# A change to a kernel

A Trainium2 kernel in raw Bass. Each change is traced through the code before it is run; then its result is given, and at the end why.

## The inputs

From the reference program:

~~~python
kernel_name = 'mk_decoder_preln_d2_seqx_r4_d26e22'
~~~

The reference program's inputs, by name, type and shape:

~~~text
x: float32 [16, 112, 256]
ctx_1024: float32 [16, 375, 256]
mask_BxS2_bf1: bool [16, 375]
L0_attn_norm_w: float32 [256]
L0_attn_norm_b: float32 [256]
L0_attn_W_in: float32 [256, 1024]
L0_attn_conv_w: float32 [512, 4]
L0_attn_conv_b: float32 [512]
L0_attn_x_proj_w: float32 [512, 33]
L0_attn_dt_w: float32 [512]
L0_attn_dt_b: float32 [512]
L0_attn_A_log: float32 [512, 16]
L0_attn_D: float32 [512]
L0_attn_W_out: float32 [512, 256]
L0_xattn_Wq: float32 [256, 256]
L0_xattn_bq: float32 [256]
L0_xattn_Wkv: float32 [256, 512]
L0_xattn_bkv: float32 [512]
L0_xattn_Wo: float32 [256, 256]
L0_xattn_bo: float32 [256]
L0_ffn_gate_w: float32 [64, 256]
L0_ffn_gate_bias: float32 [64]
L0_ffn_Wg: float32 [64, 176, 256]
L0_ffn_Wu: float32 [64, 176, 256]
L0_ffn_Wd: float32 [64, 256, 176]
L0_ffn_Sg: float32 [352, 256]
L0_ffn_Su: float32 [352, 256]
L0_ffn_Sd: float32 [256, 352]
L1_attn_W_hg: float32 [256, 1024]
L1_attn_W_out: float32 [512, 256]
L1_xattn_Wq: float32 [256, 256]
L1_xattn_bq: float32 [256]
L1_xattn_Wk: float32 [256, 256]
L1_xattn_bk: float32 [256]
L1_xattn_Wv: float32 [256, 256]
L1_xattn_bv: float32 [256]
L1_xattn_Wo: float32 [256, 256]
L1_xattn_bo: float32 [256]
L1_ffn_phi_w: float32 [2048, 256]
L1_ffn_phi_b: float32 [2048]
L1_ffn_expert_w: float32 [64, 256, 256]
L1_ffn_expert_b: float32 [64, 256]
~~~

## The kernel

This version passes the check below. Parts that the changes do not touch are left out, as marked.

~~~python
from contextlib import ExitStack, contextmanager
import numpy as np
import concourse.bass as bass
from concourse import mybir
F32 = mybir.dt.float32
I32 = mybir.dt.int32
U8 = mybir.dt.uint8
BF16 = mybir.dt.bfloat16
ALU = mybir.AluOpType
ACT = mybir.ActivationFunctionType
AX = mybir.AxisListType.X
ds = bass.ds
P = 128
B, L, D = 16, 112, 256
T = B * L
DH = D // P
CW = 448
NCH = T // CW
BPC = CW // L
# ... lines 20 to 23 left out
S2, NHEAD, HD, KC = 375, 16, 16, 125
SCALE = 64 ** -0.5
BIG = 3.0e38
E, I, NG, TOPG, TOPK = 64, 176, 8, 4, 8
# ... lines 28 to 31 left out
SI = 2 * I
NF = L // 2
TOPD = 9
NE, PS = 64, 32
NP_ = NE * PS
def chunk(i, size):
    return ds(i * size, size)
# ... lines 39 to 42 left out
class Kit:
# ... lines 44 to 46 left out
    def sem(self, name):
        self.stage_sems.append(self.nc.alloc_semaphore(name=name))
        return self.stage_sems[-1]
# ... lines 50 to 55 left out
    def sems(self, name, n):
        return [self.sem(f"{name}{i}") for i in range(n)]
    def sb(self, ctx, name, shape, dt=F32):
        self.n += 1
        return ctx.enter_context(self.nc.sbuf_tensor(f"{name}_{self.n}", shape, dt))
    def ps(self, ctx, name, shape):
        self.n += 1
        return ctx.enter_context(self.nc.psum_tensor(f"{name}_{self.n}", shape, F32))
# ... lines 64 to 66 left out
    def __init__(self, eng, sem, base=0):
        self.eng, self.sem, self.base, self.n = eng, sem, base, 0
# ... lines 69 to 71 left out
    def wait(self):
        self.eng.wait_ge(self.sem, self.base + self.n)
# ... lines 74 to 90 left out
def after_wait(eng, g):
    eng.sem_inc(g.waits_passed, 1)
def wait(eng, sem, value):
    if not isinstance(value, int) or value > 0:
        eng.wait_ge(sem, value)
# ... lines 96 to 111 left out
class LayerNorm:
    ROWS = P // NCH
# ... lines 114 to 117 left out
        self.spread, self.normed, self.done = k.kept_sem("ln_spread"), k.kept_sem("ln_normed"), k.kept_sem("ln_done")
    def __call__(self, g, src, dst, weight=None, bias=None, prefetch=None):
        k, nc, base, rows = self.k, self.k.nc, NCH * self.calls, self.ROWS
        self.calls += 1
        with ExitStack() as ctx:
# ... lines 123 to 146 left out
            def _(dve):
# ... lines 148 to 153 left out
                for i in range(NCH):
# ... lines 155 to 161 left out
                    for h in range(DH):
                        last = dve.tensor_scalar(dst[:, h, i * CW:(i + 1) * CW], sq[:, i, h], weight[:, h:h + 1], bias[:, h:h + 1], ALU.mult, ALU.add)
# ... lines 164 to 171 left out
def mamba(k, g, ins, norm):
# ... lines 173 to 175 left out
    small_loaded = k.sem("mamba_small_loaded")
    w_in_loaded = k.sem("mamba_w_in_loaded")
    with ExitStack() as ctx:
# ... lines 179 to 187 left out
        with ExitStack() as c1:
# ... lines 189 to 215 left out
            with ExitStack() as c2:
# ... lines 217 to 229 left out
                def _(dve):
                    with loop(dve, NCH) as j:
                        dve.wait_ge(silu_done, DIC * j)
                        taps = Steps(dve, tap_done, DIC * (TAPS - 1) * j)
                        for c in range(DIC):
                            dve.wait_ge(proj_ready, 2 * DIC * j + c + 1)
                            taps.did(dve.tensor_scalar(pre[:, c], xz[:, c, 0:CW], conv_w[:, c, TAPS - 1:TAPS], conv_b[:, c:c + 1], ALU.mult, ALU.add))
                            src = xz[:, c, 0:CW].rearrange("p (b l) -> p b l", l=L)
# ... lines 238 to 259 left out
        with ExitStack() as c3:
# ... lines 261 to 322 left out
            with ExitStack() as c2:
# ... lines 324 to 333 left out
                def load(sp, n, s):
                    sp.dma_start(b_all[:, s], b_dram[ds(n, 1), :].partition_broadcast(P)).then_inc(b_loaded[s], 16)
                    sp.dma_start(c_all[:, s], c_dram[ds(n, 1), :].partition_broadcast(P)).then_inc(c_loaded[s], 16)
                @block.sync
                def _(sp):
                    for s in range(2):
                        load(sp, s, s)
                    with loop(sp, 2 * NST - 2, 2) as n:
                        for s in range(2):
                            sp.wait_ge(out_ready, 2 + DIC * (n + s + 1))
                            after_wait(sp, g)
                            load(sp, n + s + 2, s)
                @block.scalar
                def _(act):
                    for hh in range(2):
                        tok = slice(hh * HW, (hh + 1) * HW)
                        with loop(act, NST, 2) as n:
                            for s in range(2):
                                for c in range(DIC):
                                    act.wait_ge(state_ready, hh * QH + DIC * (n + s) + c + 1)
                                    src = dt[:, c, tok].rearrange("p (b l) -> p b l", l=L)
                                    act.activation(by_batch[c % 2][:, :, 1:], src[:, :, 1:], ACT.Exp, scale=a_neg[:, c, ds(n + s, 1)]).then_inc(decay_ready, 1)
                @block.gpsimd
                def _(pool):
                    for hh in range(2):
                        tok = slice(hh * HW, (hh + 1) * HW)
                        with loop(pool, NST, 2) as n:
                            for s in range(2):
                                pool.wait_ge(b_loaded[s], 8 * NST * hh + 8 * n + 16)
                                for c in range(DIC):
                                    pool.wait_ge(state_ready, hh * QH + DIC * (n + s) + c + 1)
                                    pool.tensor_tensor(fed[:, c % 2], u[:, c, tok], b_all[:, s], ALU.mult).then_inc(input_ready, 1)
                @block.vector
                def _(dve):
# ... lines 368 to 374 left out
                    for hh in range(2):
                        tok = slice(hh * HW, (hh + 1) * HW)
                        with loop(dve, NST, 2) as n:
                            q0 = hh * QH + DIC * n
                            def scan(q):
# ... lines 380 to 382 left out
                                dve.tensor_tensor_scan(state[:, q % 2], decay[:, q % 2], fed[:, q % 2], 0.0, ALU.mult, ALU.add).then_inc(state_ready, 1)
                            def read_out(q):
# ... lines 385 to 388 left out
                                dve.tensor_tensor(read[:, q % 2], state[:, q % 2], c_all[:, q // DIC], ALU.mult).then_inc(out_ready, 1)
# ... lines 390 to 395 left out
                        for c in range(DIC):
                            for w in range(2):
                                part = slice(hh * HW + w * CW, hh * HW + (w + 1) * CW)
                                dve.tensor_tensor(xs[:, c, part], y[:, c, w, 0:CW], gate[:, c, part], ALU.mult).then_inc(y_done, 1)
                @block.tensor
                def _(pe):
                    pe.wait_ge(skip_ready, 1)
                    for hh in range(2):
# ... lines 404 to 417 left out
                        pe.matmul(y[0:1, 0, 0, 510:511], g.ident[:, 0:1], g.ident[:, 0:1], start=True, stop=True, skip_group_check=True).then_inc(y_ready, 1)
        add_projection(k, g, "mamba_wout", ins["mamba_w_out"], xs, DIC)
def add_projection(k, g, name, w_dram, src, kc, bias=None):
    nc = k.nc
    loaded, ready, added = k.sem(f"{name}_loaded"), k.sem(f"{name}_ready"), k.sem(f"{name}_added")
    with ExitStack() as ctx:
# ... lines 424 to 440 left out
        def _(dve):
            with loop(dve, NCH, 2) as j:
                for s in range(2):
                    for m in range(DH):
                        dve.wait_ge(ready, DH * (j + s) + m + 1)
                        x = g.x[:, m, chunk(j + s, CW)]
                        if bias is None:
                            dve.tensor_tensor(x, acc[:, s, m, 0:CW], x, ALU.add).then_inc(added, 1)
                        else:
                            dve.scalar_tensor_tensor(x, acc[:, s, m, 0:CW], bias[:, m:m + 1], x, ALU.add, ALU.add).then_inc(added, 1)
def cross_attention(k, g, ins, norm):
# ... lines 452 to 454 left out
    HALF = HD // 2
    q_dram = k.dram("xattn_q_parts", [PARTS, HD, B, NHEAD, L], BF16)
    k_dram = k.dram("xattn_k_parts", [2, PARTS, HD, NHEAD, S2], BF16)
    with ExitStack() as ctx:
        merged = k.sb(ctx, "xattn_merged", [P, DH, T])
        bias = k.sb(ctx, "xattn_bias", [P, 4 * DH])
        bq, bk, bv, bo = (bias[:, n * DH:(n + 1) * DH] for n in range(4))
        rope = k.sb(ctx, "xattn_rope", [P, 2 * (L + S2)])
        q_cos, q_sin = rope[:, 0:L], rope[:, L:2 * L]
        k_cos, k_sin = rope[:, 2 * L:2 * L + S2], rope[:, 2 * L + S2:]
# ... lines 465 to 475 stand in the diff
        q_ready, q_read, q_whole = k.sem("xattn_q_ready"), k.sem("xattn_q_read"), k.sem("xattn_q_whole")
        q_cast, q_less, q_stored = k.sem("xattn_q_cast"), k.sem("xattn_q_less"), k.sems("xattn_q_stored", 2)
        with ExitStack() as c2:
# ... lines 479 to 484 left out
            def _(sp):
                def store(j, s):
                    for n in range(PARTS):
                        sp.wait_ge(q_cast, PARTS * j + n + 1)
                        for m in range(DH):
                            for b in range(BPC):
                                to = q_dram[n, m * HALF:(m + 1) * HALF, j * BPC + b].rearrange("i h l -> h i l")
                                sp.dma_start(to, part[:, s, n, m, b * L:(b + 1) * L]).then_inc(q_stored[s], 16)
                with nc.allow_non_contiguous_dma(reason="a batch's queries of a head stand together"):
# ... lines 494 to 498 left out
            def _(pe):
                def project(j, s):
                    wait(pe, q_read, j - 1)
                    for m in range(DH):
# ... lines 503 to 509 stand in the diff
            def _(dve):
                def turned(s, to, m, table):
                    src = qp[:, s, m, 0:CW].rearrange("p (b l) -> p b l", l=L)
                    table = table.unsqueeze(1).to_broadcast([P, BPC, L])
                    return dve.scalar_tensor_tensor(turn[:, s, to].rearrange("p (b l) -> p b l", l=L), src, bq[:, m:m + 1], table, ALU.add, ALU.mult)
                def rotate(j, s):
                    dve.wait_ge(q_ready, j + 1)
                    wait(dve, q_cast, PARTS * (j - 1))
                    turned(s, 0, 0, q_cos)
                    turned(s, 1, 0, q_sin)
                    turned(s, 2, 1, q_sin)
                    turned(s, 3, 1, q_cos).then_inc(q_read, 1)
# ... lines 522 to 528 stand in the diff
            def _(act):
                def cast(j, s):
                    act.wait_ge(q_whole, j + 1)
                    wait(act, q_stored[s], 16 * PARTS * DH * BPC * (j // 2))
                    act.activation(part[:, s, 0], q[:, s], ACT.Copy).then_inc(q_cast, 1)
                    for n in range(1, PARTS):
                        act.wait_ge(q_less, (PARTS - 1) * j + n)
                        act.activation(part[:, s, n], q[:, s], ACT.Copy).then_inc(q_cast, 1)
# ... lines 537 to 545 left out
                    lessen(j, j % 2)
        ctx_loaded = k.sems("xattn_ctx_loaded", 2)
        kproj_ready, k_read, k_whole = k.sem("xattn_kproj_ready"), k.sem("xattn_k_read"), k.sem("xattn_k_whole")
        k_cast, k_less, k_stored = k.sem("xattn_k_cast"), k.sem("xattn_k_less"), k.sem("xattn_k_stored")
# ... lines 550 to 559 stand in the diff
            turn = k.sb(c2, "xattn_turn", [P, 4, S2])
            key = k.sb(c2, "xattn_key", [P, DH, S2])
# ... lines 562 to 584 stand in the diff
                    for s in range(2):
                        batch(b + (1 + s), 1 - s)
                for b in range(B - 3, B):
                    batch(b, b % 2)
            def follows(b, n=1):
                return not isinstance(b, int) or b + n < B
            def precedes(b):
                return not isinstance(b, int) or b > 0
            def ahead(b, s, h, step):
                if h < NHEAD:
# ... lines 595 to 607 stand in the diff
                            sp.dma_start(to, part[:, n, m]).then_inc(k_stored, 16)
                def load_stacks(b, s):
                    sp.wait_ge(k_stored, KW * (b + 1))
                    wait(sp, s_ready, NHEAD * (b - 1))
                    at = 0
                    for first, last in K_PARTS:
                        rows = (last - first) * HD
                        sp.dma_start(ks[at:at + rows, s], k_dram[s, first:last].rearrange("n c h t -> (n c) h t")).then_inc(ks_loaded[s], 16)
                        at += rows
                    at = 0
                    for first, last in Q_PARTS:
                        rows = (last - first) * HD
# ... lines 620 to 633 stand in the diff
            def _(pool):
                def split(b):
                    pool.wait_ge(k_read, b + 1)
                    wait(pool, k_cast, PARTS * b)
                    pool.tensor_tensor(key[:, 0], turn[:, 0], turn[:, 2], ALU.subtract)
                    pool.tensor_tensor(key[:, 1], turn[:, 1], turn[:, 3], ALU.add).then_inc(k_whole, 1)
# ... lines 640 to 645 stand in the diff
            @block.tensor
            def _(pe):
                def keys(b, s):
                    pe.wait_ge(ctx_loaded[s], 8 * (b - s) + 16)
                    wait(pe, v_read, b - 1)
                    wait(pe, k_read, b)
                    for m in range(DH):
                        for h in range(DH):
                            mm = pe.matmul(kv_ps[:, m, 0:S2], w_kv[:, h, m * P:(m + 1) * P], context[:, s, h], start=(h == 0), stop=(h == DH - 1))
                    mm.then_inc(kproj_ready, 1)
                def values(b, s):
                    pe.wait_ge(k_read, b + 2 if follows(b) else B)
                    for c in range(CK):
                        for h in range(DH):
                            mm = pe.matmul(kv_ps[0:KC, c // 2, (c % 2) * D:(c % 2 + 1) * D], context[:, s, h, c * KC:(c + 1) * KC], w_kv[:, h, D:], start=(h == 0), stop=(h == DH - 1))
                    mm.then_inc(v_ready, 1)
                def scores(b, s, h):
                    if h == 0:
# ... lines 664 to 699 stand in the diff
                values(0, 0)
                for h in range(4):
                    scores(0, 0, h)
# ... lines 703 to 709 stand in the diff
                    dve.wait_ge(kproj_ready, b + 1)
                    wait(dve, k_whole, b)
                    def turned(to, m, table):
                        return dve.scalar_tensor_tensor(turn[:, to], kv_ps[:, m, 0:S2], bk[:, m:m + 1], table, ALU.add, ALU.mult)
# ... lines 714 to 717 left out
                def bias_scores(b, s, h):
                    if h == 0:
                        dve.tensor_scalar(mask[:, s], keep[:, chunk(b, S2)], -1.0, BIG, ALU.add, ALU.mult).then_inc(mask_ready, 1)
                        dve.wait_ge(mask_ready, b + 1)
# ... lines 722 to 746 stand in the diff
                    rotate_keys(s)
                for h in range(3):
# ... lines 749 to 762 stand in the diff
                        act.wait_ge(k_whole, b + 1)
                        wait(act, k_stored, KW * b)
                    else:
                        act.wait_ge(k_less, (PARTS - 1) * b + n)
# ... lines 767 to 791 stand in the diff
                        if follows(b) and h == 11:
                            copy_values(b + 1, 1 - s)
# ... lines 794 to 803 stand in the diff
    nc = k.nc
    norm(g, g.x, g.xn)
    loaded = k.sem("gru_loaded")
    hidden_ready, gate_ready, z_done, forget_done = k.sem("gru_hidden_ready"), k.sem("gru_gate_ready"), k.sem("gru_z_done"), k.sem("gru_forget_done")
    raised, fed_done, scanned, cleared = k.sem("gru_raised"), k.sem("gru_fed_done"), k.sem("gru_scanned"), k.sem("gru_cleared")
    out_ready, added = k.sem("gru_out_ready"), k.sem("gru_added")
    with ExitStack() as ctx:
# ... lines 811 to 844 left out
        def _(act):
            act.wait_ge(cleared, 1)
            with loop(act, NCH) as j:
                for c in range(DIC):
# ... lines 849 to 851 left out
                    src = gat[:, c % 2, 0:CW].rearrange("p (b l) -> p b l", l=L)
                    dst = forget[:, c].rearrange("p (b l) -> p b l", l=L)
                    act.activation(dst[:, :, 1:], src[:, :, 1:], ACT.Sigmoid, scale=-1.0).then_inc(forget_done, 1)
        @block.vector
        def _(dve):
            dve.memset(forget[:].rearrange("p c (b l) -> p (c b) l", l=L)[:, :, 0:1], 0.0).then_inc(cleared, 1)
            with loop(dve, NCH) as j:
                dve.wait_ge(out_ready, DH * j)
                for c in range(DIC):
# ... lines 861 to 865 left out
                    dve.tensor_tensor(fed[:, c], fed[:, c], z[:, c], ALU.mult).then_inc(fed_done, 1)
                    dve.wait_ge(fed_done, n)
                    dve.wait_ge(forget_done, n)
                    dve.tensor_tensor_scan(state[:, c], forget[:, c], fed[:, c], 0.0, ALU.mult, ALU.add).then_inc(scanned, 1)
# ... lines 870 to 873 left out
def delay_attention(k, g, ins, norm):
# ... lines 875 to 878 left out
    with ExitStack() as ctx:
# ... lines 880 to 882 left out
        merged = k.sb(ctx, "delay_merged", [P, DH, T])
        bias = k.sb(ctx, "delay_bias", [P, 2 * DH])
        dft = k.sb(ctx, "delay_dft", [L, L])
        idft = k.sb(ctx, "delay_idft", [L, L])
        ctx_loaded = k.sems("delay_ctx_loaded", 2)
        staged, proj_ready, v_ready, qk_copied, v_copied = k.sem("delay_staged"), k.sem("delay_proj_ready"), k.sem("delay_v_ready"), k.sem("delay_qk_copied"), k.sem("delay_v_copied")
        dft_ready, kf_copied, crossed, summed = k.sem("delay_dft_ready"), k.sem("delay_kf_copied"), k.sem("delay_crossed"), k.sem("delay_summed")
        with ExitStack() as c2:
# ... lines 891 to 902 left out
            def _(sp):
                def load(b, s):
                    sp.dma_start(xk[:, s], ins["ctxT"][ds(b, 1), :, 0:L].rearrange("b (h p) t -> p (b h) t", p=P)).then_inc(ctx_loaded[s], 16)
# ... lines 906 to 909 left out
                sp.dma_start(bias[:], ins["delay_bias"]).then_inc(w_loaded, 16)
                for s in range(2):
                    load(s, s)
                with loop(sp, B - 2, 2) as b:
                    for s in range(2):
                        sp.wait_ge(v_ready, b + s + 1)
# ... lines 916 to 918 left out
            def _(pool):
                def stage(b, s):
                    pool.tensor_copy(xq[:, s], g.xn[:, :, chunk(b, L)]).then_inc(staged, 1)
# ... lines 922 to 928 left out
            def _(pe):
                pe.wait_ge(w_loaded, 80)
                def project(b, s):
                    pe.wait_ge(qk_copied, b)
                    pe.wait_ge(staged, b + 1 + s)
                    pe.wait_ge(ctx_loaded[s], 8 * b + 16)
# ... lines 935 to 942 left out
                    mm.then_inc(v_ready, 1)
# ... lines 944 to 1030 left out
        with ExitStack() as c2:
# ... lines 1032 to 1042 left out
            def _(dve):
                for b in range(B):
                    dve.wait_ge(shifted, b + 1)
                    for m in range(DH):
                        last = dve.tensor_scalar(merged[:, m, b * L:(b + 1) * L], agg[:, b % 2, m, 0:L][:, ::-1], bias[:, m:m + 1], None, ALU.add)
# ... lines 1048 to 1054 left out
        ps = k.ps(ctx, f"{name}_ps", [P, 2, 512])
# ... lines 1056 to 1078 left out
def soft_experts(k, g, ins, norm):
# ... lines 1080 to 1086 left out
    with ExitStack() as ctx:
# ... lines 1088 to 1093 left out
        with ExitStack() as c1:
# ... lines 1095 to 1106 left out
            staged, lg_ready, biased, maxed, lowered, exped = (k.sem(f"soft_d_{x}") for x in ("staged", "lg_ready", "biased", "maxed", "lowered", "exped"))
            summed, inverted, shared, mixed, cleared, clipped = (k.sem(f"soft_d_{x}") for x in ("summed", "inverted", "shared", "mixed", "cleared", "clipped"))
            stored = k.sems("soft_d_stored", 2)
            GN = HN // PS
            HC = HN // P
            with ExitStack() as c2:
# ... lines 1113 to 1117 left out
                total = k.sb(c2, "soft_total", [P, 2, GN])
# ... lines 1119 to 1170 left out
                def _(dve):
                    dve.memset(zero[:], 0.0).then_inc(cleared, 1)
                    dve.wait_ge(loaded, 16 * (2 + EC))
                    for a in range(2):
# ... lines 1175 to 1184 left out
                        def invert(t, s):
                            n = a * TT + t + 1
                            dve.wait_ge(exped, n)
                            dve.tensor_reduce(total[:, s], groups(power, s), AX, ALU.add).then_inc(summed, 1)
                            dve.wait_ge(summed, n)
                            dve.reciprocal(total[:, s], total[:, s]).then_inc(inverted, 1)
# ... lines 1191 to 1203 left out
        with ExitStack() as c2:
# ... lines 1205 to 1251 left out
            def _(pe):
# ... lines 1253 to 1258 left out
                def product(c, s):
# ... lines 1260 to 1262 left out
                    for n in range(EC):
                        rows = slice(n * PS, (n + 1) * PS)
# ... lines 1265 to 1268 left out
        maxed, lowered, exped, summed, inverted, shared = (k.sem(f"soft_c_{x}") for x in ("maxed", "lowered", "exped", "summed", "inverted", "shared"))
# ... lines 1270 to 1273 left out
        with ExitStack() as c2:
# ... lines 1275 to 1279 left out
            total = k.sb(c2, "soft_total2", [P, 2, PS])
# ... lines 1281 to 1296 left out
            def _(dve):
# ... lines 1298 to 1303 left out
                def invert(t, s):
                    dve.wait_ge(exped, t + 1)
                    dve.tensor_reduce(total[:, s], by_number(power, s), AX, ALU.add).then_inc(summed, 1)
                    dve.wait_ge(summed, t + 1)
                    dve.reciprocal(total[:, s], total[:, s]).then_inc(inverted, 1)
# ... lines 1309 to 1348 left out
def routed_experts(k, g, ins, norm):
# ... lines 1350 to 1355 left out
    with ExitStack() as ctx:
# ... lines 1357 to 1362 left out
        with ExitStack() as c1:
# ... lines 1364 to 1367 left out
            with ExitStack() as c2:
                def sb(name, shape, dt=F32):
                    return k.sb(c2, f"moe_{name}", shape, dt)
                gate_w = sb("gate_w", [P, DH, E])
                gate_b = sb("gate_b", [P, E])
                before = sb("before", [P, P])
# ... lines 1374 to 1390 left out
                total = sb("total", [P, TT])
# ... lines 1392 to 1414 left out
                HT = TT // 2
# ... lines 1416 to 1459 left out
                def _(dve):
# ... lines 1461 to 1487 left out
                    for t in range(TT):
                        last = dve.max(best[:, t], masked[:, t])
                    then(last)
                    for t in range(TT):
                        last = dve.match_replace(marked[:, t], best[:, t], masked[:, t], -BIG)
                    then(last)
                    then(dve.tensor_scalar(chosen[:], marked[:], -BIG, None, ALU.is_equal))
                    for t in range(TT):
                        add = dve.tensor_tensor(cum[:, t + 1], cum[:, t], chosen[:, t], ALU.add)
# ... lines 1497 to 1512 left out
                    for w in range(2):
                        part = slice(w * HT, (w + 1) * HT)
                        last = dve.tensor_tensor(key[:, part], rank_ps[:, w, 0:HT * E].rearrange("p (t e) -> p t e", e=E), base[:].unsqueeze(1).to_broadcast([P, HT, E]), ALU.add)
                    then(last)
                    then(dve.tensor_tensor(key[:], key[:], chosen[:], ALU.mult))
                    for t in range(TT):
                        last = dve.max(key8[:, t], key[:, t])
# ... lines 1520 to 1530 left out
                    for j in range(2):
                        last = dve.tensor_scalar(ended[:, j], ends[:], tile_id[:, j:j + 1], None, ALU.is_le)
# ... lines 1533 to 1537 left out
        with ExitStack() as c2:
            SC = -(-SI // P)
            rows = [min(P, SI - c * P) for c in range(SC)]
# ... lines 1541 to 1593 left out
        RING = 8
# ... lines 1595 to 1600 left out
        with ExitStack() as c2:
# ... lines 1602 to 1640 left out
            def _(pe):
# ... lines 1642 to 1654 left out
                def turn_hidden(t, s):
# ... lines 1656 to 1658 left out
                    pe.transpose(h_ps[0:I2, s % 2, P:2 * P], hid[:, s, P:I], g.ident[:]).then_inc(h_turned, 1)
# ... lines 1660 to 1666 left out
            def _(dve):
                def copy_x(t, s):
                    dve.wait_ge(x_turned, t + 1)
                    wait(dve, up_ready, t - RING + 1)
                    dve.tensor_copy(xT[:, s], x_ps[:, s % 2, 0:D]).then_inc(x_copied, 1)
                def gate(t, s):
                    dve.wait_ge(silu_done, t + 1)
                    wait(dve, h_turned, t - RING + 1)
                    dve.tensor_tensor(hid[:, s], act_g[:, s], up_ps[:, s % 2, I:2 * I], ALU.mult).then_inc(gated, 1)
# ... lines 1676 to 1681 left out
            def _(act):
                def silu(t, s):
                    act.wait_ge(up_ready, t + 1)
                    wait(act, gated, t - RING + 1)
                    act.activation(act_g[:, s], up_ps[:, s % 2, 0:I], ACT.Silu).then_inc(silu_done, 1)
                def copy_hidden(t, s):
                    act.wait_ge(h_turned, t + 1)
                    wait(act, y_ready, t - RING + 1)
                    act.activation(hT[:, s, 0:P], h_ps[:, s % 2, 0:P], ACT.Copy)
                    act.activation(hT[0:I2, s, P:2 * P], h_ps[0:I2, s % 2, P:2 * P], ACT.Copy).then_inc(h_copied, 1)
                def store(t, s):
                    act.wait_ge(y_copied, t + 1)
                    act.dma_start(y_dram[ds(t * P, P), :], y_sb[:, s]).then_inc(y_stored[s], 16)
                pipelined(act, SLOT_TILES, RING, [silu, copy_hidden, store])
                for s in range(RING):
                    act.wait_ge(y_stored[s], SLOT_TILES // RING * 16)
        FR = 4
        staged, fetched, diag_ready = k.sem("moe_f_staged"), k.sems("moe_f_fetched", FR), k.sem("moe_f_diag_ready")
        sum_ready, sum_added = k.sem("moe_f_sum_ready"), k.sem("moe_f_sum_added")
        with ExitStack() as c2:
# ... lines 1702 to 1707 left out
            def _(pool):
                def fetch(t, s):
                    wait(pool, sum_ready, t - FR + 1)
                    pool.tensor_copy(index[:, s].unsqueeze(1), slot[:, ds(t, 1)]).then_inc(staged, 1)
                    pool.wait_ge(staged, t + 1)
                    after_wait(pool, g)
# ... lines 1714 to 1717 left out
            def _(dve):
                def weigh(t, s):
                    wait(dve, sum_ready, t - FR + 1)
                    for n in range(TOPK):
                        last = dve.tensor_scalar(diag[:, s, n], g.ident[:], weight[:, ds(t, 1), n], None, ALU.mult)
                    last.then_inc(diag_ready, 1)
# ... lines 1724 to 1729 left out
            def _(pe):
                def total(t, s):
# ... lines 1732 to 1748 left out
        g.ident = k.sb(outer, "ident", [P, P])
# ... lines 1750 to 1772 left out
def transforms():
# ... lines 1774 to 1776 left out
    there = np.concatenate([np.cos(turn(f_cos)), np.sin(turn(f_sin))], axis=1)
    times = np.where((f_cos == 0) | (f_cos == NF), 1.0, 2.0)
    times = np.concatenate([times, np.full(NF - 1, 2.0)]) / (L * D)
    return there.astype(np.float32), np.ascontiguousarray((there * times).T).astype(np.float32)
def host_layout(a):
    f = {}
    c = np.ascontiguousarray
    f["xT"] = c(a["x"].reshape(T, D).T)
    f["ident"] = np.eye(P, dtype=np.float32)
    f["mamba_small"] = c(np.concatenate([
        a["L0_attn_conv_w"], a["L0_attn_conv_b"][:, None], a["L0_attn_dt_w"][:, None], a["L0_attn_dt_b"][:, None],
        a["L0_attn_D"][:, None], a["L0_attn_A_log"]], axis=1))
    f["mamba_norm"] = c(np.stack([by_partition(a["L0_attn_norm_w"]), by_partition(a["L0_attn_norm_b"])], axis=1))
    f["mamba_w_in"] = c(a["L0_attn_W_in"])
    f["mamba_xp_w"] = c(a["L0_attn_x_proj_w"][:, 1:])
    f["mamba_dt_rep"] = c(np.repeat(a["L0_attn_x_proj_w"][:, 0:1], P, axis=1))
    f["mamba_w_out"] = c(a["L0_attn_W_out"])
    paired = np.arange(D).reshape(NHEAD, HD // 2, 2).transpose(2, 0, 1).reshape(-1)
    w_k, w_v = a["L0_xattn_Wkv"][:, :D], a["L0_xattn_Wkv"][:, D:]
    b_k, b_v = a["L0_xattn_bkv"][:D], a["L0_xattn_bkv"][D:]
    f["xattn_w_q"] = c(a["L0_xattn_Wq"][:, paired])
    f["xattn_w_kv"] = c(np.concatenate([w_k[:, paired], w_v], axis=1))
    f["xattn_w_o"] = c(a["L0_xattn_Wo"])
# ... lines 1800 to 1805 stand in the diff
    f["gru_w_out"] = c(a["L1_attn_W_out"])
    f["delay_w"] = c(np.concatenate([a["L1_xattn_Wq"], a["L1_xattn_Wk"], a["L1_xattn_Wv"]], axis=1))
    f["delay_b_qk"] = c(np.concatenate([a["L1_xattn_bq"], a["L1_xattn_bk"]])[None])
    f["delay_w_o"] = c(a["L1_xattn_Wo"])
    f["delay_bias"] = c(np.concatenate([by_partition(a["L1_xattn_bv"]), by_partition(a["L1_xattn_bo"])], axis=1))
# ... lines 1811 to 1816 left out
    f["moe_before"] = (np.arange(P)[:, None] < np.arange(P)).astype(np.float32)
    f["moe_tri"] = (np.arange(NG)[:, None] > np.arange(NG)).astype(np.float32)
    f["moe_tile_id"] = np.arange(2 * P).reshape(2, P).T.astype(np.float32)
    f["moe_token"] = c(np.arange(T).reshape(TT, P).T.astype(np.int32))
    f["moe_s_up"] = c(np.concatenate([a["L0_ffn_Sg"], a["L0_ffn_Su"]]).T)
    s_down = np.zeros((-(-SI // P) * P, D), np.float32)
    s_down[:SI] = a["L0_ffn_Sd"].T
    f["moe_s_down"] = s_down
    up = np.concatenate([a["L0_ffn_Wg"], a["L0_ffn_Wu"]], axis=1).transpose(0, 2, 1)
    f["moe_w"] = np.zeros((E, P, 4 * I + 2 * D), np.float32)
# ... lines 1827 to 1837 left out
    ins = {name: nc.dram_tensor(name, v.shape, mybir.dt.from_np(v.dtype), kind="ExternalInput").ap() for name, v in arrays.items()}
# ... lines 1839 to 1842 left out
~~~

## The check

Each version is built for the chip and then run in the instruction-level simulator with its race detector on. The run must end, and the outputs must be finite and agree with the reference within bounds. A version can fail by a data race, a semaphore race, a deadlock, NaN or inf, wrong values, a read of memory that it has not written, or a refusal by the build. The simulator fills memory that was never written with NaN and refuses most reads of bytes that still belong to an earlier tile. The race detector takes semaphore waits and drains, with what follows from them, as order. Queue order serves between TensorE's matmuls and transposes, except in the row-tile case below; on another engine it does not order a compute instruction's write after an earlier compute instruction's read, whatever the distance. It also counts as data races, when nothing orders them, two engines on one PSUM bank and 32-partition quadrant, reads included; two matmuls from different row tiles of one tiling mode into one bank and quadrant; and two Pool instructions in which different Q7 cores both read or both write the same 16 partitions, the cores being counted from each operand's start partition. A wait on an engine's compute instruction covers its earlier compute instructions. Most reads of SBUF or PSUM bytes last written under another tensor's name are refused, padding included.

## Change 1, to the kernel above

~~~diff
--- before.py
+++ after.py
@@ -465,11 +465,13 @@
         w_q = k.sb(ctx, "xattn_w_q", [P, DH, D])
         w_kv = k.sb(ctx, "xattn_w_kv", [P, DH, 2 * D])
         keep = k.sb(ctx, "xattn_keep", [L, B * S2], U8)
+        own_rows = k.sb(ctx, "xattn_own_rows", [NHEAD, D])
         small_loaded, kv_loaded = k.sem("xattn_small_loaded"), k.sem("xattn_kv_loaded")
         def prefetch(sp):
             sp.dma_start(w_q[:], ins["xattn_w_q"].rearrange("(h p) n -> p h n", p=P)).then_inc(small_loaded, 16)
             sp.dma_start(bias[:], ins["xattn_bias"]).then_inc(small_loaded, 16)
             sp.dma_start(rope[:], ins["xattn_rope"]).then_inc(small_loaded, 16)
+            sp.dma_start(own_rows[:], ins["xattn_own_rows"]).then_inc(small_loaded, 16)
             sp.dma_start(w_kv[:], ins["xattn_w_kv"].rearrange("(h p) n -> p h n", p=P)).then_inc(kv_loaded, 16)
             sp.dma_start(keep[:], ins["xattn_keep"].partition_broadcast(L)).then_inc(kv_loaded, 16)
         norm(g, g.x, g.xn, prefetch=prefetch)
@@ -503,7 +505,7 @@
                         for h in range(DH):
                             mm = pe.matmul(qp[:, s, m, 0:CW], w_q[:, h, m * P:(m + 1) * P], g.xn[:, h, chunk(j, CW)], start=(h == 0), stop=(h == DH - 1))
                     mm.then_inc(q_ready, 1)
-                pe.wait_ge(small_loaded, 48)
+                pe.wait_ge(small_loaded, 64)
                 for j in range(NCH):
                     project(j, j % 2)
             @block.vector
@@ -522,7 +524,7 @@
                     dve.wait_ge(q_read, j + 1)
                     dve.tensor_tensor(q[:, s, 0], turn[:, s, 0], turn[:, s, 2], ALU.subtract)
                     dve.tensor_tensor(q[:, s, 1], turn[:, s, 1], turn[:, s, 3], ALU.add).then_inc(q_whole, 1)
-                dve.wait_ge(small_loaded, 48)
+                dve.wait_ge(small_loaded, 64)
                 for j in range(NCH):
                     rotate(j, j % 2)
             @block.scalar
@@ -550,10 +552,14 @@
         ks_loaded, qs_loaded = k.sems("xattn_ks_loaded", 2), k.sems("xattn_qs_loaded", 2)
         v_ready, v_read, mask_ready = k.sem("xattn_v_ready"), k.sem("xattn_v_read"), k.sem("xattn_mask_ready")
         s_ready, biased, p_ready, t_ready = k.sem("xattn_s_ready"), k.sem("xattn_biased"), k.sem("xattn_p_ready"), k.sem("xattn_t_ready")
-        pt_ready, pv_done = k.sems("xattn_pt_ready", 2), k.sem("xattn_pv_done")
-        inverted, o_normed, o_turned, o_stored = k.sem("xattn_inverted"), k.sem("xattn_o_normed"), k.sem("xattn_o_turned"), k.sem("xattn_o_stored")
+        pt_ready, pv_done, v_cleared = k.sems("xattn_pt_ready", 2), k.sem("xattn_pv_done"), k.sem("xattn_v_cleared")
+        inverted, r_turned, r_copied, r_ready = k.sem("xattn_inverted"), k.sem("xattn_r_turned"), k.sem("xattn_r_copied"), k.sem("xattn_r_ready")
+        r_spread = k.sem("xattn_r_spread")
+        o_scaled, o_stored = k.sem("xattn_o_scaled"), k.sem("xattn_o_stored")
         CK = S2 // KC
-        RING = 4
+        RING, PT_RING = 4, 8
+        QUAD = 4
+        QUADS = NHEAD // QUAD
         KW, KL, QL = 16 * PARTS * DH, 16 * len(K_PARTS), 16 * len(Q_PARTS)
         with ExitStack() as c2:
             context = k.sb(c2, "xattn_context", [P, 2, DH, S2])
@@ -562,23 +568,29 @@
             part = k.sb(c2, "xattn_part", [P, PARTS, DH, S2], BF16)
             ks = k.sb(c2, "xattn_ks", [P, 2, NHEAD, S2], BF16)
             qs = k.sb(c2, "xattn_qs", [P, 2, NHEAD, L], BF16)
-            v = k.sb(c2, "xattn_v", [KC, 2, CK, D])
+            v = k.sb(c2, "xattn_v", [KC, 2, CK, NHEAD, 2 * HD])
             mask = k.sb(c2, "xattn_mask", [L, 2, S2])
             sm = k.sb(c2, "xattn_sm", [L, RING, S2])
             least = k.sb(c2, "xattn_least", [L, 2, NHEAD])
             prob = k.sb(c2, "xattn_prob", [L, RING, S2])
             total = k.sb(c2, "xattn_total", [L, 2, NHEAD])
-            pt = k.sb(c2, "xattn_pt", [KC, RING, CK, L])
-            o_sb = k.sb(c2, "xattn_o_sb", [L, 2, D])
+            pt = k.sb(c2, "xattn_pt", [KC, PT_RING, CK, L])
+            recip = k.sb(c2, "xattn_recip", [NHEAD, L])
+            spread = k.sb(c2, "xattn_spread", [P, DH * L])
+            o_sb = k.sb(c2, "xattn_o_sb", [P, 2, DH * L])
             kv_ps = k.ps(c2, "xattn_kv_ps", [P, 2, 512])
             s_ps = k.ps(c2, "xattn_s_ps", [P, 2, 512])
             pt_ps = k.ps(c2, "xattn_pt_ps", [P, 2, 512])
-            o_ps = k.ps(c2, "xattn_o_ps", [P, 2, 512])
+            o_ps = k.ps(c2, "xattn_o_ps", [P, 512])
+            r_ps = k.ps(c2, "xattn_r_ps", [P, 512])
             block = c2.enter_context(nc.Block())
             def turned_probs(n):
                 return pt_ps[0:KC, n % 2, 0:CK * L].rearrange("p (c l) -> p c l", l=L)
-            def sums_turned(s):
-                return o_ps[:, s, D:D + DH * L].rearrange("p (h l) -> p h l", h=DH)
+            def head(n):
+                return n // (2 * QUAD) * 2 * QUAD + n % QUAD * 2 + n // QUAD % 2
+            def sums(s, m=None):
+                return o_ps[:, s * DH * L:(s + 1) * DH * L] if m is None else o_ps[:, (s * DH + m) * L:(s * DH + m + 1) * L]
+            recip_ps = r_ps[0:NHEAD, DH * L:(DH + 1) * L]
             def batches(eng, batch):
                 batch(0, 0)
                 with loop(eng, B - 4, 2) as b:
@@ -595,13 +607,14 @@
                     step(b, s, h)
                 elif follows(b):
                     step(b + 1, 1 - s, h - NHEAD)
+            def load_context(queue, b, s):
+                queue.dma_start(context[:, s], ins["ctxT"][ds(b, 1)].rearrange("b (h p) t -> p (b h) t", p=P)).then_inc(ctx_loaded[s], 16)
             @block.sync
             def _(sp):
-                def load_context(b, s):
-                    sp.dma_start(context[:, s], ins["ctxT"][ds(b, 1)].rearrange("b (h p) t -> p (b h) t", p=P)).then_inc(ctx_loaded[s], 16)
                 def store_parts(b, s):
                     wait(sp, ks_loaded[s], KL // 2 * (b - s))
                     sp.wait_ge(k_cast, PARTS * (b + 1))
+                    after_wait(sp, g)
                     for n in range(PARTS):
                         for m in range(DH):
                             to = k_dram[s, n, m * HALF:(m + 1) * HALF].rearrange("i h t -> h i t")
@@ -620,14 +633,12 @@
                         sp.dma_start(qs[at:at + rows, s], q_dram[first:last, :, ds(b, 1)].rearrange("n c b h l -> (n c) (b h) l")).then_inc(qs_loaded[s], 16)
                         at += rows
                 for s in range(2):
-                    load_context(s, s)
+                    load_context(sp, s, s)
                 for s in range(2):
                     store_parts(s, s)
                     load_stacks(s, s)
                 with loop(sp, B - 2, 2) as b:
                     for s in range(2):
-                        sp.wait_ge(v_ready, b + s + 1)
-                        load_context(b + s + 2, s)
                         store_parts(b + s + 2, s)
                         load_stacks(b + s + 2, s)
             @block.gpsimd
@@ -640,6 +651,7 @@
                     for n in range(PARTS - 1):
                         pool.wait_ge(k_cast, PARTS * b + n + 1)
                         pool.tensor_tensor(key[:], key[:], part[:, n], ALU.subtract).then_inc(k_less, 1)
+                pool.memset(v[:], 0.0).then_inc(v_cleared, 1)
                 split(0)
                 with loop(pool, B - 1) as b:
                     split(b + 1)
@@ -664,36 +676,48 @@
                         pe.wait_ge(ks_loaded[s], KL // 2 * (b - s) + KL)
                         pe.wait_ge(qs_loaded[s], QL // 2 * (b - s) + QL)
                     wait(pe, biased, NHEAD * b + h - 1)
-                    pe.matmul(s_ps[0:L, h % 2, 0:S2], qs[:, s, h], ks[:, s, h], start=True, stop=True).then_inc(s_ready, 1)
+                    pe.matmul(s_ps[0:L, h % 2, 0:S2], qs[:, s, head(h)], ks[:, s, head(h)], start=True, stop=True).then_inc(s_ready, 1)
                 def turn_probs(b, s, h):
                     pe.wait_ge(p_ready, NHEAD * b + h + 1)
                     wait(pe, pt_ready[h % 2], NHEAD // 2 * b + h // 2)
                     for c in range(CK):
                         mm = pe.transpose(turned_probs(h)[:, c], prob[:, h % RING, c * KC:(c + 1) * KC], g.ident[0:L, 0:L])
                     mm.then_inc(t_ready, 1)
-                def weigh(b, s, h):
-                    if h == 0:
+                def weigh(b, s, r):
+                    if r == 0:
                         pe.wait_ge(v_read, b + 1)
-                    pe.wait_ge(pt_ready[h % 2], NHEAD // 2 * b + h // 2 + 1)
+                    for half in range(2):
+                        pe.wait_ge(pt_ready[half], NHEAD // 2 * b + QUAD // 2 * (r + 1))
                     for c in range(CK):
-                        mm = pe.matmul(o_ps[0:L, s, h * HD:(h + 1) * HD], pt[:, h % RING, c], v[:, s, c, h * HD:(h + 1) * HD], start=(c == 0), stop=(c == CK - 1))
+                        for i in range(QUAD):
+                            n = r * QUAD + i
+                            rows = slice(i * 2 * HD, (i + 1) * 2 * HD)
+                            mm = pe.matmul(sums(s, r // 2)[rows], v[:, s, c, head(n)], pt[:, n % PT_RING, c], start=(r % 2 == 0 and c == 0), stop=(r % 2 == 1 and c == CK - 1),
+                                           tile_position=(0, i * 2 * HD), skip_group_check=True)
                     mm.then_inc(pv_done, 1)
-                def turn_sums(b, s):
-                    pe.wait_ge(o_normed, b + 1)
+                def turn_recip(b, s):
+                    pe.wait_ge(inverted, b + 1)
+                    wait(pe, o_scaled, b)
+                    pe.transpose(recip_ps, total[:, s], g.ident[0:L, 0:L]).then_inc(r_turned, 1)
+                def spread_recip(b):
+                    pe.wait_ge(r_copied, b + 1)
                     for m in range(DH):
-                        mm = pe.transpose(sums_turned(s)[:, m], o_sb[:, s, m * P:(m + 1) * P], g.ident[0:L, 0:L])
-                    mm.then_inc(o_turned, 1)
+                        mm = pe.matmul(r_ps[:, m * L:(m + 1) * L], own_rows[:, m * P:(m + 1) * P], recip[:], start=True, stop=True)
+                    mm.then_inc(r_ready, 1)
                 def batch(b, s):
                     for h in range(NHEAD):
                         ahead(b, s, h + 4, scores)
                         ahead(b, s, h + 2, turn_probs)
-                        weigh(b, s, h)
+                        if h % QUAD == QUAD - 1:
+                            weigh(b, s, h // QUAD)
                         if follows(b, 2) and h == 2:
                             keys(b + 2, s)
                         if follows(b) and h == 8:
                             values(b + 1, 1 - s)
-                        if h == 4 and precedes(b):
-                            turn_sums(b - 1, 1 - s)
+                        if h == 2 and precedes(b):
+                            turn_recip(b - 1, 1 - s)
+                        if h == 5 and precedes(b):
+                            spread_recip(b - 1)
                 pe.wait_ge(kv_loaded, 32)
                 for s in range(2):
                     keys(s, s)
@@ -703,7 +727,8 @@
                 for h in range(2):
                     turn_probs(0, 0, h)
                 batches(pe, batch)
-                turn_sums(B - 1, 1)
+                turn_recip(B - 1, 1)
+                spread_recip(B - 1)
             @block.vector
             def _(dve):
                 def rotate_keys(b):
@@ -722,25 +747,27 @@
                     wait(dve, p_ready, NHEAD * b + h + 1 - RING)
                     dve.wait_ge(s_ready, NHEAD * b + h + 1)
                     after_wait(dve, g)
-                    dve.tensor_tensor_reduce(sm[:, h % RING], s_ps[0:L, h % 2, 0:S2], mask[:, s], -SCALE, BIG, ALU.add, ALU.min, least[:, s, h:h + 1]).then_inc(biased, 1)
+                    dve.tensor_tensor_reduce(sm[:, h % RING], s_ps[0:L, h % 2, 0:S2], mask[:, s], -SCALE, BIG, ALU.add, ALU.min, least[:, s, head(h):head(h) + 1]).then_inc(biased, 1)
                 def copy_probs(b, s, h):
-                    wait(dve, pv_done, NHEAD * b + h + 1 - RING)
+                    wait(dve, pv_done, QUADS * b + h // QUAD + 1 - PT_RING // QUAD)
                     dve.wait_ge(t_ready, NHEAD * b + h + 1)
-                    dve.tensor_copy(pt[:, h % RING], turned_probs(h)).then_inc(pt_ready[0], 1)
-                def norm_sums(b, s):
+                    dve.tensor_copy(pt[:, h % PT_RING], turned_probs(h)).then_inc(pt_ready[0], 1)
+                def invert(b, s):
                     dve.wait_ge(p_ready, NHEAD * (b + 1))
                     dve.reciprocal(total[:, s], total[:, s]).then_inc(inverted, 1)
-                    dve.wait_ge(inverted, b + 1)
-                    dve.wait_ge(pv_done, NHEAD * (b + 1))
-                    dve.tensor_tensor(o_sb[:, s].rearrange("p (n d) -> p n d", d=HD), o_ps[0:L, s, 0:D].rearrange("p (n d) -> p n d", d=HD),
-                                      total[:, s].unsqueeze(2).to_broadcast([L, NHEAD, HD]), ALU.mult).then_inc(o_normed, 1)
+                def scale_sums(b, s):
+                    dve.wait_ge(pv_done, QUADS * (b + 1))
+                    dve.wait_ge(r_spread, b + 1)
+                    dve.tensor_tensor(o_sb[:, s], sums(s), spread[:], ALU.mult).then_inc(o_scaled, 1)
                 def batch(b, s):
                     for h in range(NHEAD):
                         ahead(b, s, h + 3, bias_scores)
                         if h % 2 == 1:
                             ahead(b, s, h + 1, copy_probs)
                         if h == 1 and precedes(b):
-                            norm_sums(b - 1, 1 - s)
+                            invert(b - 1, 1 - s)
+                        if h == 7 and precedes(b):
+                            scale_sums(b - 1, 1 - s)
                         if follows(b, 2) and h == 4:
                             rotate_keys(b + 2)
                 for s in range(2):
@@ -749,14 +776,20 @@
                     bias_scores(0, 0, h)
                 copy_probs(0, 0, 0)
                 batches(dve, batch)
-                norm_sums(B - 1, 1)
+                invert(B - 1, 1)
+                scale_sums(B - 1, 1)
             @block.scalar
             def _(act):
                 def copy_values(b, s):
-                    wait(act, pv_done, NHEAD * (b - 1))
+                    wait(act, pv_done, QUADS * (b - 1))
                     act.wait_ge(v_ready, b + 1)
+                    if follows(b, 2):
+                        load_context(act, b + 2, s)
                     for c in range(CK):
-                        last = act.activation(v[:, s, c], kv_ps[0:KC, c // 2, (c % 2) * D:(c % 2 + 1) * D], ACT.Copy)
+                        to = v[:, s, c].rearrange("p (n e) d -> p n e d", e=2)
+                        src = kv_ps[0:KC, c // 2, (c % 2) * D:(c % 2 + 1) * D].rearrange("p (n e d) -> p n e d", e=2, d=HD)
+                        for e in range(2):
+                            last = act.activation(to[:, :, e, e * HD:(e + 1) * HD], src[:, :, e], ACT.Copy)
                     last.then_inc(v_read, 1)
                 def cast_keys(b, n):
                     if n == 0:
@@ -767,25 +800,35 @@
                     act.activation(part[:, n], key[:], ACT.Copy).then_inc(k_cast, 1)
                 def exponentiate(b, s, h):
                     if h == 0:
-                        wait(act, o_normed, b - 1)
+                        wait(act, r_turned, b - 1)
                     wait(act, t_ready, NHEAD * b + h + 1 - RING)
                     act.wait_ge(biased, NHEAD * b + h + 1)
-                    act.activation(prob[:, h % RING], sm[:, h % RING], ACT.Exp, bias=least[:, s, h:h + 1], scale=-1.0, accum_out=total[:, s, h:h + 1]).then_inc(p_ready, 1)
+                    act.activation(prob[:, h % RING], sm[:, h % RING], ACT.Exp, bias=least[:, s, head(h):head(h) + 1], scale=-1.0, accum_out=total[:, s, head(h):head(h) + 1]).then_inc(p_ready, 1)
                 def copy_probs(b, s, h):
-                    wait(act, pv_done, NHEAD * b + h + 1 - RING)
+                    wait(act, pv_done, QUADS * b + h // QUAD + 1 - PT_RING // QUAD)
                     act.wait_ge(t_ready, NHEAD * b + h + 1)
-                    act.activation(pt[:, h % RING], turned_probs(h), ACT.Copy).then_inc(pt_ready[1], 1)
+                    act.activation(pt[:, h % PT_RING], turned_probs(h), ACT.Copy).then_inc(pt_ready[1], 1)
+                def copy_recip(b):
+                    act.wait_ge(r_turned, b + 1)
+                    act.activation(recip[:], recip_ps, ACT.Copy).then_inc(r_copied, 1)
+                def copy_spread(b):
+                    act.wait_ge(r_ready, b + 1)
+                    act.activation(spread[:], r_ps[:, 0:DH * L], ACT.Copy).then_inc(r_spread, 1)
                 def store_sums(b, s):
-                    act.wait_ge(o_turned, b + 1)
+                    act.wait_ge(o_scaled, b + 1)
                     for m in range(DH):
-                        last = act.activation(merged[:, m, chunk(b, L)], sums_turned(s)[:, m], ACT.Identity, bias=bv[:, m:m + 1])
+                        last = act.activation(merged[:, m, chunk(b, L)], o_sb[:, s, m * L:(m + 1) * L], ACT.Identity, bias=bv[:, m:m + 1])
                     last.then_inc(o_stored, 1)
                 def batch(b, s):
                     for h in range(NHEAD):
                         ahead(b, s, h + 3, exponentiate)
                         if h % 2 == 0:
                             ahead(b, s, h + 1, copy_probs)
-                        if h == 5 and precedes(b):
+                        if h == 3 and precedes(b):
+                            copy_recip(b - 1)
+                        if h == 6 and precedes(b):
+                            copy_spread(b - 1)
+                        if h == 9 and precedes(b):
                             store_sums(b - 1, 1 - s)
                         if follows(b, 2) and h in (7, 10, 13):
                             cast_keys(b + 2, (h - 7) // 3)
@@ -794,10 +837,13 @@
                 for s in range(2):
                     for n in range(PARTS):
                         cast_keys(s, n)
+                act.wait_ge(v_cleared, 1)
                 copy_values(0, 0)
                 for h in range(3):
                     exponentiate(0, 0, h)
                 batches(act, batch)
+                copy_recip(B - 1)
+                copy_spread(B - 1)
                 store_sums(B - 1, 1)
         add_projection(k, g, "xattn_wo", ins["xattn_w_o"], merged, DH, bo)
 def min_gru(k, g, ins, norm):
@@ -1800,6 +1846,7 @@
     f["xattn_bias"] = c(np.concatenate([by_partition(v) for v in (
         a["L0_xattn_bq"][paired], b_k[paired], b_v, a["L0_xattn_bo"])], axis=1))
     f["xattn_rope"] = c(np.concatenate([*rotary(L), *rotary(S2)], axis=1))
+    f["xattn_own_rows"] = (np.arange(NHEAD)[:, None] == np.arange(D) // HD).astype(np.float32)
     f["xattn_keep"] = c(a["mask_BxS2_bf1"]).reshape(B * S2).view(np.uint8)
     f["ctxT"] = c(a["ctx_1024"].transpose(0, 2, 1))
     f["gru_w"] = c(a["L1_attn_W_hg"])
~~~

### Trace

1. The hunks, in order.
- New SBUF `own_rows` [16, 256], a fourth load on `small_loaded`; waits 48 become 64.
- New semaphores `v_cleared`, `r_turned`, `r_copied`, `r_ready`, `r_spread`, `o_scaled`; PT_RING 8, QUAD 4, QUADS 4.
- `v` doubles to [125, 2, 3, 16, 32]; `pt` has 8 slots; new `recip`, `spread`; `o_ps` becomes one bank [128, 512]; new bank `r_ps`; `head`, `sums`, `recip_ps`.
- `load_context` in the loop moves from SP to ACT; `after_wait` is added in `store_parts`.
- Pool memsets `v`.
- PE: `scores` uses `head(h)`; `weigh` works per quad; `turn_recip` (h=2), `spread_recip` (h=5).
- DVE: `invert` (h=1), `scale_sums` (h=7).
- ACT: `copy_values` writes half-blocks; `copy_recip` (h=3), `copy_spread` (h=6), `store_sums` (h=9).
- The host builds `own_rows`.

2. Loads and space. Four DMAs of 16 give 64, and both waits take the full count. `own_rows` is read by PE in the later block, after PE's wait for 64. PSUM: kv 2 + s 2 + pt 2 + o 1 + r 1 = 8 banks, which fits. SBUF grows by about 6 KiB for `v`, 5.25 KiB for `pt` and under 3 KiB for the rest; the total cannot be formed from the printed lines.

3. Values. head(0..7) = 0,2,4,6,1,3,5,7 and head(8..15) = 8,10,12,14,9,11,13,15. At r=0, rows 32i..32i+31 of `sums(s, 0)` receive head 2i, whose values sit in columns 0:16 of its block (e=0) with zeros in 16:32. At r=1 head 2i+1 adds with values in 16:32. Partition p of half m therefore holds channel 128m+p, of head (128m+p)//16, which matches `own_rows`. `total` is indexed by `head(h)`, so `recip` row n is head n. The zeros come from the memset, and `act.wait_ge(v_cleared, 1)` precedes `copy_values(0, 0)`; PE reads `v` after `v_read`. The layout is consistent.

4. Written-bits. `start=(r % 2 == 0 and c == 0)` fires once per quadrant i at r=0 and r=2. The Trainium skill, PSUM — Partial Sum Buffer, states that such a matmul clears the bits, not the data, of the whole bank on the quadrants it writes. At r=2 the m=0 group (r=0,1) is already closed, and the next batch starts after r=3 closed. No open group loses its bits, so the sums hold.

5. The `pt` ring. `copy_probs(b, h)` waits `pv_done` ≥ 4b + h//4 − 1. For h=8, b=0 this is 1: quad 0, the reader of slot 0, is done. For h=0, b=1 it is 3: quad 2 of batch 0, heads 8 to 11, slots 0 to 3. `weigh` waits each `pt_ready` ≥ 8b + 2(r+1), two even and two odd heads per quad. Both directions close.

6. Context on ACT. `copy_values(b)` waits `v_ready` ≥ b+1, so `values(b)` and the earlier `keys(b)` have read `context[:, s]` before load b+2 overwrites it. `keys(b+2)` waits 8(b+2−s)+16: for b=0, 32, the second load on slot 0. One DMA per semaphore is in flight, since load b+4 follows `values(b+2)`. `keys(b+2)` sits at h=2 of PE's batch b and `copy_values(b)` at h=11 of ACT's batch b−1, so no cycle forms there. The body of `batches` is partly left out.

7. The reciprocal chain on `r_ps`. `turn_recip(b)` waits `inverted` ≥ b+1 and `o_scaled` ≥ b. `scale_sums(b−1)` waited `r_spread` ≥ b, so ACT's reads of the bank for b−1 are finished. `copy_recip` follows `r_turned`, `spread_recip` follows `r_copied`, `copy_spread` follows `r_ready`. The write of `spread` for b follows `r_ready` ← `turn_recip(b)` ← `o_scaled` ≥ b, the DVE read for b−1. `recip` for b is written after `r_turned` ≥ b+1, which covers PE's earlier `spread_recip(b−1)`. `exponentiate(b, h=0)` waits `r_turned` ≥ b−1, the last reader of `total[:, s]`. This chain is ordered throughout.

8. The bank of `o_ps`. Before the change each slot s had its own bank. Now `sums(0)` is columns 0:224 and `sums(1)` columns 224:448 of one 512-column bank, bytes 0 to 895 and 896 to 1791, on all four quadrants. Are DVE's read of one slot and PE's write of the other ordered?
- The read: `dve.tensor_tensor(o_sb[:, s], sums(s), spread[:], ALU.mult).then_inc(o_scaled, 1)`, issued as `scale_sums(0, 0)` at h=7 of DVE's batch 1. It waits `pv_done` ≥ 4 and `r_spread` ≥ 1.
- `r_spread` ≥ 1 follows `r_ready` ≥ 1 from `spread_recip(0)` at h=5 of PE's batch 1. That covers `weigh(1, 1, 0)` at h=3, so quad 0 comes before the read.
- `weigh(1, 1, 1)` at PE's h=7 comes after `spread_recip(0)`. It waits `pt_ready[half]` ≥ 8+4 = 12, heads 4 and 6 on DVE, copied at DVE's h=3 and h=5, both before `scale_sums`.
- Other PE waits up to that point: `scores` for head 11 at h=7 waits `biased` ≥ 16+10 = 26, that is head 9 of batch 1, biased at DVE's h=6. Head 10 is biased at h=7, still ahead of `scale_sums` in the loop body. `turn_probs` for head 9 waits `p_ready` ≥ 26, `exponentiate` of head 9, behind the same `biased` count, and `pt_ready[1]` ≥ 12 from ACT. Head 8 at h=6 waits `pt_ready[0]` ≥ 12, head 6.
- PE's `o_scaled` wait is `wait(pe, o_scaled, b)` in `turn_recip(0)` with value 0, skipped; the next is in batch 2.
So nothing from `scale_sums(0)` reaches `weigh(1, 1, 1)`.

9. The reverse order. Does the DVE read come after `weigh(1, 1, 1)`? That needs `pv_done` ≥ 6, or a wait on later PE work, directly or through another engine. DVE's waits before it: `copy_probs` of head 8 at h=7 waits `pv_done` ≥ 4+2−1 = 5 and `t_ready` ≥ 25, from PE's h=6. `bias_scores` of head 10 waits `s_ready` ≥ 27, PE's h=6, and `p_ready` ≥ 23. `copy_spread(0)` at ACT's h=6 follows `exponentiate` of head 9 (`t_ready` ≥ 22) and `copy_probs` of head 7 (`pv_done` ≥ 4, `t_ready` ≥ 24). None reaches PE's h=7 `weigh`. The Trainium skill, PSUM — Partial Sum Buffer, states that two engines on one bank and quadrant collide even at disjoint columns. The TensorE write to columns 224:336 and the VectorE read of 0:224 are unordered on every schedule.

10. Remaining places. `o_sb[:, s]` for b+2 is written after `r_spread` ≥ b+3, from ACT's later `copy_spread`, which covers `store_sums(b)`. `copy_values(b)` waits 4(b−1), all of batch b−2, the reader of `v[:, s]`. The quad matmuls use column tile 32i equal to the output's start partition and share one row tile. `scale_sums` has one PSUM input.

11. Weighing. Values, rings and the reciprocal chain close, and no wait cycle appears in the steps traced. The one fault is the shared `o_ps` bank: `scale_sums(0, 0)` against `weigh(1, 1, 1)` in batch 1, independent of timing. The forecast is a data race by PSUM bank conflict.

Verdict before the run: it fails with a data race (chance of passing: 5 in 100).

### Result

The version failed with a data race.

~~~text
PsumBankConflict: PSUM bank conflict (core 0): DVE READ(xattn_o_ps_79) and the earlier PE WRITE(xattn_o_ps_79) both use PSUM bank 6, partitions 0-31, and nothing orders them: the earlier instruction is PE instruction #680 and engine DVE is only synchronized with PE instructions through #671.
Prior Instruction I-2360 :  PE Matmult out=[dt.float32@xattn_o_ps_79_set+224:[[512, 32], [1, 112]]] in=[dt.float32@xattn_pt_72_set+1456:[[2688, 125], [1, 112]], dt.float32@xattn_v_66_set+2080:[[3072, 125], [1, 32]]] start_tensor_calc=False stop_tensor_calc=False tile_size=(128, 32) tile_position=(0, 0) 
Current Instruction I-3505 : DVE TensorTensor wait:S[xattn_r_spread]>=R[DVE_tmp_3415] out=[dt.float32@xattn_o_sb_75_set:[[448, 128], [1, 224]]] in=[dt.float32@xattn_o_ps_79_set:[[512, 128], [1, 224]], dt.float32@xattn_spread_74_set:[[224, 128], [1, 224]]] op=AluOpType.mult  update:S[xattn_o_scaled]++1
~~~

## Trying a fix

Steps 8 and 9 found this: bank 6 is `o_ps`, PE #680 at `+224` is `weigh` on `sums(1)`, and DVE I-3505 reads `sums(0)`, synchronized only through #671. With all 8 banks taken, `weigh` at r=1 must wait until the previous batch's `scale_sums` is done.

~~~diff
--- before.py
+++ after.py
@@ -687,4 +687,6 @@
                     if r == 0:
                         pe.wait_ge(v_read, b + 1)
+                    if r == 1:
+                        wait(pe, o_scaled, b)
                     for half in range(2):
                         pe.wait_ge(pt_ready[half], NHEAD // 2 * b + QUAD // 2 * (r + 1))
~~~

`r_spread` already puts quad 0 before each read, and the new wait puts quads 1 to 3 after it. The new risk is a deadlock. `scale_sums(b - 1)` needs `spread_recip` from PE's h=5, and the DVE and ACT work before it needs scores and turns only through PE's h=6, so the wait at h=7 can pass. The final `scale_sums` has no later `weigh`. A fault hidden behind the first, in values or in left-out lines, remains possible. Chance of passing: 88 in 100.

The patched version passed the check.

The run confirms that `wait(pe, o_scaled, b)` at r=1 closes the conflict and brings no deadlock; the version was not run on a chip. It is a cure: quad 0 precedes the read, quads 1 to 3 follow. It gives up PE's overlap of quad 1 with a pending `scale_sums`. "must wait" is too strong: with a two-bank `o_ps`, each batch's reciprocals could use the spare columns of its own bank, the spread overwriting the turned reciprocals once they are copied, which would free `r_ps`.

## Why change 1 failed

By the Trainium skill, PSUM — Partial Sum Buffer, two engines must not access one bank and quadrant at once, even at disjoint columns. Before the change `o_ps` had `[P, 2, 512]`, so DVE's read of one slot and PE's writes to the other used different banks. A chip is harmed too: by that page, overlap raises `PSUM_COLLISION` with wrong reads (not run).

The trace in hindsight. Steps 8 and 9 decided it: they named the shared bank and the pair that the message reports, and their semaphore counts hold on recount.

Step 8 is false in "with value 0, skipped": `wait` skips only Python integers, and batch 1 runs inside `loop`, where the message shows a wait against a register. The wait is issued with value 0 and met at once.

Step 6 is false in "The body of `batches` is partly left out": diff and listing together print all of it; only `loop` is left out.

The open SBUF total of step 2 is settled, since the version built. The trace named no second fault, and the patched version showed none.

To carry over. When double-buffered PSUM slots are packed into one bank, check each engine's access to one slot against every other engine's access to the other slot on the same quadrant: each such pair must be ordered, and disjoint columns do not separate them.
